# A change to a kernel

A Trainium2 kernel in Tile for eight cores. Each change is traced through the code before it is run; then its result is given, and at the end why.

## The inputs

From the reference program:

~~~python
kernel_name = 'mk_audio_tower_d1_tok_audfeat512_r4_4d97aa'
~~~

The reference program's inputs, by name, type and shape, before any split over the cores:

~~~text
x: bfloat16 [16, 750, 7]
L0_tok_W: bfloat16 [128, 4680]
L0_tok_b: bfloat16 [128]
L0_attn_W: bfloat16 [128, 128]
L0_ffn_router_w: bfloat16 [16, 128]
L0_ffn_router_b: bfloat16 [16]
L0_ffn_w1: bfloat16 [16, 512, 128]
L0_ffn_b1: bfloat16 [16, 512]
L0_ffn_w2: bfloat16 [16, 128, 512]
L0_ffn_b2: bfloat16 [16, 128]
~~~

## The kernel

This version passes the check below. Parts that the changes do not touch are left out, as marked.

~~~python
import concourse.bass as bass
import concourse.tile as tile
from concourse import mybir
F32 = mybir.dt.float32
BF16 = mybir.dt.bfloat16
U32 = mybir.dt.uint32
AF = mybir.ActivationFunctionType
OP = mybir.AluOpType
AX = mybir.AxisListType
T = 749
NT = 6
TS = 127
LAST = T - 5 * TS
EPS = 1e-5
ALPHA = 0.25
NB = 27
ND = 11
# ... lines 18 to 33 stand in the diff
            "L0_ffn_b1": (c8, None)}
def bc(ap, axis, n):
    a = ap.unsqueeze(axis)
    shape = list(a.shape)
    shape[axis] = n
    return a.broadcast_to(shape)
class _V:
    def __init__(self, t=None, tag=None):
        self.t, self.tag = t, tag
        self.writers, self.ops, self.slot = [], [], None
# ... lines 44 to 56 stand in the diff
        o = _Op()
        o.alts = dict(zip(eng.split("|"), dur)) if "|" in eng else None
        if o.alts:
            eng = eng.split("|")[0]
            dur = dur[0]
            if self.FLEX < 0:
                o.alts, fn = None, lambda f=fn, e=eng: f(e)
        o.eng, o.dur, o.fn, o.idx = eng, dur, fn, len(self.ops)
        o.lat = self.LAT[eng] if lat is None else lat
        o.deps, o.succ, o.alloc, o.vals, o.order = set(after) | set(behind), [], [], set(), set(behind)
        o.prio, o.table = self.bias, table
        for v in r:
            o.deps.update(v.writers)
        for v in w:
            if v.tag and not v.ops:
                o.alloc.append(v)
            elif v.tag:
                o.deps.add(v.ops[0])
            v.writers.append(o)
        for v in list(r) + list(w):
            if o not in v.ops:
                v.ops.append(o)
            o.vals.add(v)
        o.deps.discard(o)
        o.order -= set(after)
        for v in r:
            o.order.difference_update(v.writers)
        self.ops.append(o)
        return o
    def emit(self):
        for o in self.ops:
            o.left = len(o.deps)
            o.ready = 0.0
            o.end = None
            for d in o.deps:
                d.succ.append(o)
# ... lines 93 to 98 stand in the diff
            k = slot[1]
            return 0.0 if k is None else max([t for (b_, e_), t in used.items() if b_ == k and e_ != eng], default=0.0)
        def pick(tg, eng):
            return sorted((max(t, bank_free(x, eng)), t, q) for q, (t, x) in enumerate(free[tg]))
        eng_t = {}
        cand = {}
        def offer(o):
            for e in o.alts or (o.eng,):
                cand.setdefault(e, []).append(o)
        for o in self.ops:
            if not o.left:
                offer(o)
        order, table, switches = [], None, 0
        n = len(self.ops)
        while n:
            best = None
            for e, lst in cand.items():
                te = eng_t.get(e, 0.0)
                starts = []
                for o in lst:
                    s = max(te, o.ready)
                    if o.alts and any(max(eng_t.get(f, 0.0), o.ready) + d + (0.0 if e == o.eng else self.FLEX) < s + o.alts[e] for f, d in o.alts.items() if f != e):
                        continue
                    if o.table and table and o.table != table:
                        s += self.SWITCH if o.table == "G" else self.BACK
# ... lines 124 to 141 left out
                s, o = max((x for x in starts if x[0] <= smin + 0.02), key=lambda x: (x[1].prio, -x[1].idx))
                urgent = [x for x in starts if x[0] <= smin + min(self.HOLD, o.dur) and x[1].prio > o.prio + 400.0]
                if urgent:
                    s, o = min(urgent, key=lambda x: (x[0], -x[1].prio))
# ... lines 146 to 151 left out
            if o.alts:
                o.eng, o.dur, o.lat = e, o.alts[e], self.LAT[e]
            if o.table and table and o.table != table:
                s -= self.SWITCH if o.table == "G" else self.BACK
# ... lines 156 to 165 left out
            for v in o.vals:
                if v.slot is not None and v.slot[1] is not None:
                    used[v.slot[1], o.eng] = o.end + o.lat
            for q in o.succ:
                q.left -= 1
                q.ready = max(q.ready, o.end + (0.0 if o in q.order else o.lat))
                if not q.left:
                    offer(q)
            for v in o.vals:
                if v.slot is not None and all(q.end is not None for q in v.ops):
                    free[v.tag].append((max(q.end + q.lat for q in v.ops), v.slot))
# ... lines 177 to 179 left out
        self.span = max(o.end for o in self.ops)
        busy = {}
        for o in self.ops:
            busy[o.eng] = busy.get(o.eng, 0) + o.dur
        print("planned", self.span, switches, busy)
def kernel(tc, ins, outs):
# ... lines 186 to 190 left out
    with ExitStack() as es:
# ... lines 192 to 196 left out
        G = _Graph()
# ... lines 198 to 203 left out
        def V(name=None, shape=None, dt=BF16, tag=None):
            return _V(None if tag else sb(name, shape, dt), tag)
# ... lines 206 to 212 left out
        E = {"DVE": nc.vector, "POOL": nc.gpsimd, "ACT": nc.scalar}
        cp = {"DVE": nc.vector.tensor_copy, "POOL": nc.gpsimd.tensor_copy, "ACT": nc.scalar.copy}
        def pe(cols, n=1, f=1):
            return n * f * max(cols * 0.000513, 0.05)
        def dve(n, k=1.04):
            return 0.07 + n * k * 1e-3
        def act(n, bias=False):
            return (0.15 if bias else 0.05) + n * 0.83e-3
# ... lines 221 to 224 left out
        tagged("FT", 5, [128, 128]); tagged("x2T", 4, [128, 128]); tagged("xT", 6, [128, 128]); tagged("P", 2, [128, 6, 128]); tagged("PT", 3, [128, 6, 128])
        G.bias = 4000.0
        G.op("ACT", 1.3, lambda: nc.scalar.preload_act_table_set("natural_log_exp_and_others"))
        G.bias = 3000.0
# ... lines 229 to 234 left out
        def spdma(fn, r=(), w=(), lat=2.4, after=()):
            spq.append(G.op("SP", 0.38, fn, r=r, w=w, lat=lat, after=after, behind=spq[-1:]))
        if True:
            xz = [G.op("DVE", 0.05, lambda b=b: nc.vector.memset(xw[b].t[:], 0.0), w=[xw[b]]) for b in range(2)]
        for b in range(2):
# ... lines 240 to 246 left out
            if b == 0:
                spdma(lambda: nc.sync.dma_start(out=x0.t[:], in_=bc(x[:, 0, :], 0, 128)), w=[x0])
        spdma(lambda: nc.sync.dma_start(out=Wsb.t[:, 0:4680], in_=W[:, :]), w=[Wsb], lat=6.2)
        def load(name, shape, src_):
            v = V(name, shape)
            spdma(lambda: nc.sync.dma_start(out=v.t[:], in_=src_), w=[v], lat=6.3)
            return v
        Wa = load("Wa", [128, 128], ins["L0_attn_W"][:, :])
        tagged("wn", 2, [128, 8, 128])
        w1n, w2n = V(tag="wn"), V(tag="wn")
        spdma(lambda: nc.sync.dma_start(out=w1n.t[:].rearrange("p (e c) d -> p e c d", c=4), in_=ins["L0_ffn_w1"].rearrange("e (c p) d -> p e c d", p=128)), w=[w1n], lat=7.0)
        b1n = load("b1n", [8, 128], ins["L0_ffn_b1"][:, :].rearrange("e (c f) -> (e c) f", f=128))
        spdma(lambda: nc.sync.dma_start(out=w2n.t[:].rearrange("p (e c) d -> p e (c d)", c=4), in_=ins["L0_ffn_w2"].rearrange("e d f -> d e f")), w=[w2n], lat=7.1)
# ... lines 260 to 283 left out
        for c_, lim in ((0, TS), (1, LAST)):
            G.op("POOL", 0.2, lambda c_=c_, lim=lim: nc.gpsimd.affine_select(
                out=valid.t[:, c_:c_ + 1], in_=ones32.t[:, 0:1], pattern=[[0, 1]], compare_op=OP.is_ge,
                fill=0.0, base=lim - 1, channel_multiplier=-1), r=[ones32], w=[valid])
        G.op("POOL", 0.3, lambda: nc.gpsimd.affine_select(
            out=ident.t[:], in_=ones.t[:], pattern=[[1, 128]], compare_op=OP.is_equal, fill=0.0, base=0, channel_multiplier=-1), r=[ones], w=[ident])
# ... lines 290 to 292 left out
        G.op("DVE", 0.15, lambda: nc.vector.tensor_tensor(out=Uin.t[:], in0=Ust.t[:], in1=ident.t[:], op=OP.add), r=[Ust, ident], w=[Uin])
        G.op("DVE", 0.2, lambda: nc.vector.tensor_copy(E127.t[:], ident.t[:, 127:128].broadcast_to([128, 128])), r=[ident], w=[E127])
        G.op("DVE", 0.15, lambda: nc.vector.tensor_scalar(out=mqk.t[:], in0=Ust.t[:], scalar1=-1e30, scalar2=None, op0=OP.mult), r=[Ust], w=[mqk])
        warm = V(tag="m")
        keep, G.bias = G.bias, 0.0
# ... lines 298 to 302 left out
        G.bias = keep
        def outer(eng, o, a, v):
            n, k = a.shape[1], a.shape[2]
            eng.tensor_tensor(out=o, in0=bc(a, 3, 8), in1=bc(v, 2, k), op=OP.mult)
# ... lines 307 to 309 left out
        def startup(b):
# ... lines 311 to 326 left out
            G.op("POOL", 0.15, lambda: nc.gpsimd.tensor_scalar(out=S1.t[:, :, 0], in0=tio.t[:], scalar1=c749, scalar2=None, op0=OP.mult), r=[tio], w=[S1])
            G.op("POOL", 0.15, lambda: nc.gpsimd.tensor_scalar(out=dx.t[:, 0:5, 0], in0=valid.t[:, 0:1].broadcast_to([128, 5]), scalar1=c749, scalar2=None, op0=OP.mult), r=[valid], w=[dx])
            G.op("POOL", 0.15, lambda: nc.gpsimd.tensor_scalar(out=dx.t[:, 5:6, 0], in0=valid.t[:, 1:2], scalar1=c749, scalar2=None, op0=OP.mult), r=[valid], w=[dx])
            xt = xw[b]
            G.op("DVE", 0.12, lambda: nc.vector.tensor_tensor(out=dx.t[:, :, 1:8], in0=xt.t[:, :, 7:14], in1=xt.t[:, :, 0:7], op=OP.subtract), r=[xt], w=[dx])
            G.op("DVE", 0.12, lambda: nc.vector.tensor_tensor(out=S1.t[:, :, 1:8], in0=xt.t[:, :, 0:7], in1=bc(x0.t[:, b, :], 1, 6), op=OP.subtract), r=[xt, x0], w=[S1])
            G.op("DVE", 0.12, lambda: nc.vector.scalar_tensor_tensor(out=M1.t[:], in0=dx.t[:], scalar=0.5, in1=S1.t[:], op0=OP.mult, op1=OP.add), r=[dx, S1], w=[M1])
# ... lines 334 to 336 left out
            G.op("DVE", 0.12, lambda: nc.vector.scalar_tensor_tensor(out=Bv.t[:], in0=S1.t[:], scalar=0.5, in1=t1.t[:], op0=OP.mult, op1=OP.add), r=[S1, t1], w=[Bv])
            G.op("DVE", 0.12, lambda: nc.vector.scalar_tensor_tensor(out=Cv.t[:], in0=S1.t[:], scalar=1.0 / 6.0, in1=t2.t[:], op0=OP.mult, op1=OP.add), r=[S1, t2], w=[Cv])
# ... lines 339 to 342 left out
                G.op("DVE", 0.13, lambda i=i: nc.vector.tensor_tensor(
                    out=R.t[:, i, :], in0=(P2.t[:, 0, :] if i == 1 else R.t[:, i - 1, :]), in1=P2.t[:, i, :], op=OP.add),
                    r=[P2] + ([R] if i > 1 else []), w=[R])
# ... lines 346 to 348 left out
            G.op("DVE", dve(384), lambda: nc.vector.tensor_tensor(out=M2.t[:], in0=s2v(), in1=BD.t[:], op=OP.add), r=[s2, BD], w=[M2])
            G.op("DVE", dve(384), lambda: nc.vector.scalar_tensor_tensor(out=N2.t[:], in0=s2v(), scalar=0.5, in1=CD.t[:], op0=OP.mult, op1=OP.add), r=[s2, CD], w=[N2])
# ... lines 351 to 370 left out
                    G.op("DVE", 0.6, lambda: nc.vector.tensor_copy(v.t[0:mn], b3(pt.t)[0:mn]), r=[pt], w=[v])
# ... lines 372 to 374 left out
        def transpose_small(src, n, name):
            p_ = V(tag="s")
            d_ = V(name, [128, n])
            G.op("PE", pe(n), lambda: nc.tensor.transpose(b3(p_.t)[:, 0, 0:n], src.t[:], ident.t[0:n, 0:n]), r=[src, ident], w=[p_])
# ... lines 379 to 392 left out
        G.bias = 1500.0
        rsw, vw, vw2 = V("rsw", [128, 8], F32), V("vw", [128, 8], F32), V("vw2", [128, 8], F32)
        G.op("DVE", dve(1024), lambda: nc.vector.tensor_reduce(out=rsw.t[:], in_=w1n.t[:], axis=AX.X, op=OP.add), r=[w1n], w=[rsw])
        G.op("DVE", 0.07, lambda: nc.vector.scalar_tensor_tensor(out=vw.t[:], in0=rsw.t[:], scalar=-ALPHA, in1=b1T.t[:], op0=OP.mult, op1=OP.add), r=[rsw, b1T], w=[vw])
        G.op("DVE", 0.07, lambda: nc.vector.tensor_scalar(out=vw2.t[:], in0=vw.t[:], scalar1=1.0 / (128 * ALPHA), scalar2=None, op0=OP.mult), r=[vw], w=[vw2])
        G.op("POOL", pool(1024), lambda: nc.gpsimd.tensor_tensor(out=w1n.t[:], in0=w1n.t[:], in1=bc(vw2.t[:], 2, 128), op=OP.add), r=[w1n, vw2], w=[w1n])
        for half_ in range(2):
            def wtr(h):
                pt = V(tag="g")
                src = w1n if h == 0 else w2n
                def tr():
                    for q in range(8):
                        s_ = src.t[:, q, :]
                        nc.tensor.transpose(b3(pt.t)[:, q, :], s_, ident.t[:])
                G.op("PE", pe(128, 8), tr, r=[src, ident], w=[pt])
# ... lines 408 to 415 left out
        G.op("POOL", 3.0, gather_w, r=[wsh], w=[wall], lat=14.0)
        G.bias = 3000.0
        H = big.tile([128, 12, 128], F32, name="H")
        Y = [V(f"Y{n}", [128, 128], F32) for n in range(12)]
        Hv = [_V(H) for n in range(12)]
# ... lines 421 to 424 left out
        KT = [_V(KTt[n // 6]) for n in range(12)]
        K1 = [V(f"K1{n}", [128, 129]) for n in range(12)]
        Xrt = [sb(f"Xr{b}", [128, 6, 2, ROW]) for b in range(2)]
        Xrf = [t[:].bitcast(F32) for t in Xrt]
        x2 = [_V(Xrt[n // 6]) for n in range(12)]
        keep, G.bias = G.bias, 100.0
        for n in range(12):
            G.op("POOL", 0.1, lambda n=n: nc.gpsimd.tensor_copy(K1[n].t[:, 128:129], valid.t[:, 0:1]), r=[valid], w=[K1[n]])
        G.bias = keep
        def layer_norm(srcv, src, dstv, dst, nm, shift=0.0, on_pool=False, npool=False):
            sh = V(f"sh{nm}", [128, 1], F32)
            sh2 = V(f"sg{nm}", [128, 1], F32) if shift else sh
            st = V(f"st{nm}", [128, 6], F32)
            mv = V(f"mv{nm}", [128, 2], F32)
            ve = V(f"ve{nm}", [128, 1], F32)
            rs = V(f"rs{nm}", [128, 1], F32)
            G.op("DVE", 0.2, lambda: nc.vector.bn_stats(out=st.t[:], in_=src), r=[srcv], w=[st])
            G.op("DVE", 0.08, lambda: nc.vector.bn_aggr(out=mv.t[:], in_=st.t[:]), r=[st], w=[mv])
            if not on_pool:
                ln_op.append(G.op("ACT", 0.19, lambda: nc.scalar.activation(out=ve.t[:], in_=mv.t[:, 1:2], func=AF.Ln, bias=epst.t[:], scale=1.0), r=[mv, epst], w=[ve], table="E"))
                G.op("ACT", 0.1, lambda: nc.scalar.activation(out=rs.t[:], in_=ve.t[:], func=AF.Exp, scale=-0.5), r=[ve], w=[rs], table="E")
# ... lines 446 to 452 stand in the diff
                G.op("POOL", 0.35 if not shift else 0.5, lambda: nc.gpsimd.tensor_scalar(out=dst, in0=bc(src, 1, 2) if shift else src, scalar1=rs.t[:], scalar2=sh2.t[:], op0=OP.mult, op1=OP.add), r=[srcv, sh2, rs], w=[dstv])
                return
            G.op("ACT", 0.13 + act(128 * (2 if shift else 1), True), lambda: nc.scalar.activation(out=dst, in_=bc(src, 1, 2) if shift else src, func=AF.Identity, bias=sh2.t[:], scale=rs.t[:]), r=[srcv, sh2, rs], w=[dstv])
        def transpose_to(dstv, srcv, src=None):
            p_ = V(tag="s")
            G.op("PE", pe(128), lambda: nc.tensor.transpose(b3(p_.t)[:, 0, :], srcv.t[:] if src is None else src, ident.t[:]), r=[srcv, ident], w=[p_])
            G.op("ACT|DVE", (act(128), 0.135), lambda e_: cp[e_](dstv.t[:], b3(p_.t)[:, 0, :]), r=[p_], w=[dstv])
        OHa = [V(f"OHa{b}", [128, 6, 2, 16]) for b in range(2)]
        pfa = [V(f"pfa{b}", [128, 6, 2], F32) for b in range(2)]
        carry = {}
        GT, GTv = [V(f"GT{b}", [128, 768]) for b in range(2)], [[], []]
        keep, G.bias = G.bias, 100.0
        for b in range(2):
            G.op("POOL", 0.4, lambda b=b: nc.gpsimd.memset(GT[b].t[:], 0.0), w=[GT[b]])
        G.bias = keep
        sm_op, ln_op = [], []
        last = {}
        def token_tile(b, i):
# ... lines 471 to 474 left out
            last["P3"] = [G.op("DVE", dve(512), lambda: outer(nc.vector, P3.t[:].unsqueeze(1), M2.t[:, i:i + 1, :], dx.t[:, i:i + 1, :]), r=[M2, dx], w=[P3], behind=list(last.get("P3", ())) + list(last.get(f"o{n - AHEAD}", ())))]
# ... lines 476 to 486 left out
                G.op("DVE", 0.07, lambda: nc.vector.tensor_copy(nca.t[:], f3(m3.t)[:, :, 127]), r=[m3], w=[nca])
            else:
                ca = carry[b]
                def evac():
                    for c in range(4):
                        nc.scalar.activation(out=M3T.t[:, c, :], in_=f3(m3.t)[:, c, :], func=AF.Identity, bias=ca.t[:, c:c + 1], scale=1.0)
                G.op("ACT", 4 * act(128, True), evac, r=[m3, ca], w=[M3T])
                G.op("DVE", 0.07, lambda: nc.vector.tensor_tensor(out=nca.t[:], in0=f3(m3.t)[:, :, 127], in1=ca.t[:], op=OP.add), r=[m3, ca], w=[nca])
# ... lines 495 to 498 left out
            def half(hf):
# ... lines 500 to 506 left out
                G.op("DVE", dve(512), lambda: nc.vector.tensor_tensor(out=gp.t[:], in0=f3(g.t), in1=bc(dx.t[:, i, js], 2, 128), op=OP.mult), r=[g, dx], w=[gp])
# ... lines 508 to 513 left out
                G.op("POOL", 1.2, lambda: nc.gpsimd.tensor_tensor(out=gs.t[:], in0=gps[0].t[:], in1=gps[1].t[:], op=OP.add), r=gps, w=[gs])
# ... lines 515 to 524 left out
        def attn_tile(b, i):
# ... lines 526 to 528 left out
            layer_norm(Y[n], Y[n].t[:], xh[n], xh[n].t[:], f"a{n}", 0.0, n >= LNP, n >= NPL)
# ... lines 530 to 537 left out
            P, pt, PT, o_ = V(tag="P"), V(tag="t"), V(tag="PT"), V(tag="s")
# ... lines 539 to 547 left out
            G.op("PE", pe(128 * nk) + pe(128), mms, r=[xT[n], ident, mqk] + KT[b6:b6 + nk], w=[q[0] for q in scs] + [P])
            for gi, (sc, k0, kn) in enumerate(scs):
                G.op("DVE", dve(128 * kn), lambda gi=gi, sc=sc, kn=kn: nc.vector.tensor_reduce(out=mx.t[:, gi:gi + 1], in_=f3(sc.t)[:, 0:kn, :], axis=AX.XY, op=OP.max), r=[sc], w=[mx])
            if len(scs) == 1:
                G.op("DVE", 0.07, lambda: nc.vector.tensor_scalar(out=nm.t[:], in0=mx.t[:, 0:1], scalar1=-1.0, scalar2=None, op0=OP.mult), r=[mx], w=[nm])
            else:
                G.op("DVE", 0.07, lambda: nc.vector.tensor_scalar(out=nm.t[:], in0=mx.t[:, 0:1], scalar1=mx.t[:, 1:2], scalar2=-1.0, op0=OP.max, op1=OP.mult), r=[mx], w=[nm])
            for (sc, k0, kn) in scs:
                sm_op.append(G.op("ACT", act(128 * kn, True), lambda sc=sc, k0=k0, kn=kn: nc.scalar.activation(
                    out=P.t[:, k0:k0 + kn, :], in_=f3(sc.t)[:, 0:kn, :], func=AF.Exp, bias=nm.t[:], scale=1.0), r=[sc, nm], w=[P], table="E"))
            def mmt():
                for k in range(nk):
                    nc.tensor.transpose(b3(pt.t)[:, k, :], P.t[:, k, :], ident.t[:])
            G.op("PE", pe(128, nk), mmt, r=[P, ident], w=[pt, PT])
# ... lines 562 to 566 left out
            rs, hx = V(f"rsm{n}", [128, 1], F32), _V(H)
            G.op("DVE", 0.07, lambda: nc.vector.reciprocal(out=rs.t[:], in_=o_.t[:, 128:129]), r=[o_], w=[rs])
            G.op("POOL", 0.38, lambda: nc.gpsimd.tensor_tensor(out=H[:, n, :], in0=Y[n].t[:], in1=xh[n].t[:], op=OP.add), r=[Y[n], xh[n]], w=[hx])
            G.op("DVE", 0.263, lambda: nc.vector.scalar_tensor_tensor(out=H[:, n, :], in0=o_.t[:, 0:128], scalar=rs.t[:], in1=H[:, n, :], op0=OP.mult, op1=OP.add), r=[o_, rs, hx], w=[Hv[n]])
            xr = Xrt[b][:, i, 0, 0:128]
            layer_norm(Hv[n], H[:, n, :], x2[n], Xrt[b][:, i, :, 0:128], f"f{n}", ALPHA, n >= LNP, n >= NPL)
# ... lines 573 to 576 left out
            nm1, zz, e2, ee = V(f"nm1{n}", [128, 1], F32), V(f"zz{n}", [128, 1], F32), V(f"e2{n}", [128, 1], F32), V(f"ee{n}", [128, 16], F32)
            idf, OH, OHs = V(f"idf{n}", [128, 2], F32), _V(OHa[b].t), V(f"OHs{n}", [128, 16])
            pa, pr = V(f"pa{n}", [128, 16], F32), V(f"pr{n}", [128, 2, 16], F32)
            pf, pu = _V(pfa[b].t), V(f"pu{n}", [128, 2], U32)
            rk = V(tag="s")
            G.op("DVE", 0.09, lambda: nc.vector.tensor_tensor(out=L.t[:], in0=lg.t[:, 0:16], in1=rbB.t[:], op=OP.add), r=[lg, rbB], w=[L])
            G.op("DVE", 0.09, lambda: nc.vector.max(out=M.t[:], in_=L.t[:]), r=[L], w=[M])
            G.op("DVE", 0.09, lambda: nc.vector.max_index(out=I.t[:], in_max=M.t[:], in_values=L.t[:]), r=[M, L], w=[I])
            G.op("DVE|POOL", (0.07, 0.13), lambda e_: E[e_].tensor_scalar(out=nm1.t[:], in0=M.t[:, 0:1], scalar1=-1.0, scalar2=None, op0=OP.mult), r=[M], w=[nm1])
            G.op("ACT", 0.3, lambda: nc.scalar.activation(out=ee.t[:], in_=L.t[:], func=AF.Exp, bias=nm1.t[:], scale=1.0, accum_out=zz.t[:]), r=[L, nm1], w=[ee, zz], table="E")
            G.op("ACT", 0.19, lambda: nc.scalar.activation(out=e2.t[:], in_=M.t[:, 1:2], func=AF.Exp, bias=nm1.t[:], scale=1.0), r=[M, nm1, ee], w=[e2], table="E")
            g0 = _V(True)
            G.op("DVE", 0.07, lambda: nc.vector.reciprocal(out=Xrf[b][:, i, 0, 65:66], in_=zz.t[:]), r=[zz], w=[g0])
# ... lines 590 to 596 stand in the diff
            if i:
                G.op("DVE|POOL", (0.08, 0.14), lambda e_: E[e_].tensor_tensor(out=tot.t[:], in0=OHs.t[:], in1=prev.t[:], op=OP.add), r=[OHs, prev], w=[tot])
            seen[b] = tot
            def mrk():
                nc.tensor.matmul(rk.t[:, 0:16], lhsT=Ust.t[:], rhs=OHs.t[:], start=True, stop=(i == 0))
                if i:
                    nc.tensor.matmul(rk.t[:, 0:16], lhsT=ones.t[:], rhs=prev.t[:], start=False, stop=True)
            G.op("PE", 0.1, mrk, r=[Ust, ones, OHs] + ([prev] if i else []), w=[rk])
            G.op("DVE", 0.09, lambda: nc.vector.tensor_tensor(out=pa.t[:], in0=rk.t[:, 0:16], in1=ebase.t[:], op=OP.add), r=[rk, ebase], w=[pa])
            G.op("DVE|POOL", (0.1, 0.17), lambda e_: E[e_].tensor_tensor(out=pr.t[:], in0=OH.t[:, i], in1=bc(pa.t[:], 1, 2), op=OP.mult), r=[OH, pa], w=[pr])
            G.op("DVE", 0.1, lambda: nc.vector.tensor_reduce(out=pf.t[:, i], in_=pr.t[:], axis=AX.X, op=OP.add), r=[pr], w=[pf, pfa[b]])
            G.op("DVE|POOL", (0.13, 0.19), lambda e_: E[e_].tensor_scalar(out=pu.t[:], in0=pf.t[:, i], scalar1=padp.t[:, pc:pc + 1], scalar2=None, op0=OP.add), r=[pf, padp], w=[pu])
            def scatter(k):
                one = nc.gpsimd.indirect_dma_start(
                    out=Xs[b][:, :], out_offset=bass.IndirectOffsetOnAxis(ap=pu.t[:, k:k + 1], axis=0),
                    in_=Xrf[b][:, i, k, :], in_offset=None, bounds_check=NS * 128 - 1, oob_is_err=False)
                for other in done[b]:
                    tc.declare_no_dep(one.ins, other.ins, reason="the scatters of a sequence write distinct rows")
                done[b].append(one)
            for k in range(2):
                v = _V(Xs[b])
                G.op("POOL", 0.96, lambda k=k: scatter(k), r=[pu, x2[n], g0, meta[b], Xsv[b]], w=[v], lat=3.2)
                scv[b].append(v)
# ... lines 620 to 626 stand in the diff
            GTv[b].append(tv)
            G.bias = keep
            hi = TS if i < 5 else LAST
            if b and not i:
                return
            v = _V(Hd[b])
            G.op("SP", 0.38, lambda: nc.sync.dma_start(out=Hd[b][TS * i:TS * i + hi, :], in_=H[0:hi, n, :]), r=[Hv[n]], w=[v], lat=2.3)
            hdv[b].append(v)
        G.bias = 200.0
        iota16 = V("iota16", [128, 16], F32)
        ebase = V("ebase", [128, 16], F32)
        e6 = V("e6", [128, 16], F32)
        kio = V("kio", [128, 6], F32)
        jio = V("jio", [128, 1], F32)
        tokf = V("tokf", [128, 6], F32)
        padi = V("padi", [128, 2], F32)
        padp = V("padp", [128, 2], F32)
# ... lines 644 to 649 left out
        G.op("POOL", 0.2, lambda: nc.gpsimd.iota(iota16.t[:], pattern=[[1, 16]], base=0, channel_multiplier=0, **io), w=[iota16])
# ... lines 651 to 653 left out
        G.op("POOL", 0.2, lambda: nc.gpsimd.iota(jio.t[:], pattern=[[0, 1]], base=0, channel_multiplier=1, **io), w=[jio])
# ... lines 655 to 657 left out
        G.op("DVE", 0.1, lambda: nc.vector.tensor_copy(id32.t[:], ident.t[0:32, 0:32]), r=[ident], w=[id32])
        G.op("POOL", 2.7, lambda: nc.gpsimd.memset(zrow.t[:].bitcast(F32), 0.0), w=[zrow])
        for (pd, val) in ((padi, 100.0), (padp, 1.0e6)):
            G.op("POOL", 0.15, lambda pd=pd, val=val: nc.gpsimd.tensor_scalar(
                out=pd.t[:], in0=valid.t[:], scalar1=-val, scalar2=val, op0=OP.mult, op1=OP.add), r=[valid], w=[pd])
        ti, tm = V("ti", [128, 6], mybir.dt.int32), V("tm", [128, 6], mybir.dt.int32)
        tu, tn, tw = V("tu", [128, 6], F32), V("tn", [128, 6], F32), V("tw", [128, 6], F32)
        G.op("DVE", 0.08, lambda: nc.vector.tensor_scalar(out=tu.t[:], in0=tio.t[:], scalar1=127.0, scalar2=-127.0, op0=OP.max, op1=OP.add), r=[tio], w=[tu])
        G.op("DVE", 0.08, lambda: nc.vector.tensor_scalar(out=tw.t[:], in0=tio.t[:], scalar1=127.0, scalar2=1.0, op0=OP.min, op1=OP.add), r=[tio], w=[tw])
        G.op("DVE", 0.08, lambda: nc.vector.tensor_scalar(out=ti.t[:], in0=tu.t[:], scalar1=13108.0, scalar2=None, op0=OP.mult), r=[tu], w=[ti])
        G.op("DVE", 0.08, lambda: nc.vector.tensor_scalar(out=tm.t[:], in0=ti.t[:], scalar1=16, scalar2=None, op0=OP.arith_shift_right), r=[ti], w=[tm])
        G.op("DVE", 0.08, lambda: nc.vector.scalar_tensor_tensor(out=tn.t[:], in0=tm.t[:], scalar=-639.0, in1=tw.t[:], op0=OP.mult, op1=OP.add), r=[tm, tw], w=[tn])
        G.op("DVE", 0.08, lambda: nc.vector.scalar_tensor_tensor(out=tokf.t[:], in0=tu.t[:], scalar=128.0, in1=tn.t[:], op0=OP.mult, op1=OP.add), r=[tu, tn], w=[tokf])
        Xs = [nc.dram_tensor(f"xslots{b}", [NS * 128, ROW // 2], F32) for b in range(2)]
        Hd = [nc.dram_tensor(f"hres{b}", [752, 128], F32) for b in range(2)]
        Xsv = [_V(Xs[b]) for b in range(2)]
        meta = [_V(Xrt[b]) for b in range(2)]
        scv, hdv, done, seen = [[], []], [[], []], [[], []], {}
        zf = lambda: zrow.t[:].bitcast(F32)
        FR = NS * ROW // 2
        for b in range(2):
            for c0 in range(0, FR, 3072):
                spdma(lambda b=b, c0=c0, c1=min(FR, c0 + 3072): nc.sync.dma_start(
                    out=Xs[b][:, :].rearrange("(p j) r -> p (j r)", p=128)[:, c0:c1], in_=zf()[:, 0:c1 - c0]), r=[zrow], w=[Xsv[b]], lat=14.0)
            z7 = _V(Hd[b])
            spdma(lambda b=b: nc.sync.dma_start(out=Hd[b][749:752, :], in_=zf()[0:3, 0:128]), r=[zrow], w=[z7])
            hdv[b].append(z7)
            for k in range(2):
                G.op("POOL", 0.12, lambda b=b, k=k: nc.gpsimd.tensor_copy(Xrf[b][:, :, k, 64], tokf.t[:]), r=[tokf], w=[meta[b]])
        Xg = [V(f"Xg{b}", [128, NB, ROW // 2], F32) for b in range(2)]
        Xgv = [[_V(Xg[b].t) for j in range(NB)] for b in range(2)]
# ... lines 689 to 692 left out
        H2ab = _V(True)
        pcu = V("pcu", [128, 12], U32)
# ... lines 695 to 698 left out
        def blocks(b):
            tot = seen[b]
            rk = V(tag="s")
            cmp_, nb = V(f"cmp{b}", [128, 16, 5], F32), V(f"nb{b}", [128, 16], F32)
            cb, cx, val = V(f"cb{b}", [128, 16], F32), V(f"cx{b}", [128, 16], F32), V(f"val{b}", [128, 16], F32)
            l1, l0, oh, pv = [V(f"{q}{b}", [32, 16], F32) for q in ("bl1", "bl0", "boh", "bpv")]
            ea, un, sm = V(f"ea{b}", [32, 2], F32), V(f"un{b}", [32, 1], F32), V(f"sm{b}", [32, 1], F32)
            tp = V(tag="s")
            P = slice(0, 32)
            G.op("PE", 0.06, lambda: nc.tensor.matmul(rk.t[:, 0:16], lhsT=ones.t[:], rhs=tot.t[:], start=True, stop=True), r=[ones, tot], w=[rk])
            G.op("DVE", 0.17, lambda: nc.vector.tensor_tensor(out=cmp_.t[:], in0=bc(rk.t[:, 0:16], 2, 5), in1=bc(kio.t[:, 1:6], 1, 16), op=OP.is_gt), r=[rk, kio], w=[cmp_])
            G.op("DVE", 0.17, lambda: nc.vector.tensor_reduce(out=nb.t[:], in_=cmp_.t[:], axis=AX.X, op=OP.add), r=[cmp_], w=[nb])
# ... lines 711 to 724 stand in the diff
            G.op("PE", 0.4, mt, r=[ea, id32], w=[tp])
            G.op("DVE", 0.08, lambda: nc.vector.tensor_scalar(out=be[b][0].t[:], in0=tp.t[0:1, 0:ND], scalar1=15.0, scalar2=float(WE), op0=OP.min, op1=OP.mult), r=[tp], w=[be[b][0]])
            G.op("DVE", 0.08, lambda: nc.vector.tensor_scalar(out=be[b][1].t[:], in0=tp.t[0:1, 32:32 + ND], scalar1=float(NS - 1), scalar2=128.0, op0=OP.min, op1=OP.mult), r=[tp], w=[be[b][1]])
            v = _V(True)
            rg = {}
            keep, G.bias = G.bias, G.bias if b == 0 else 0.0
            for g in range(4):
                G.op("SP", 0.38, lambda g=g: nc.sync.dma_start(
                    out=Xg[b].t[:, 4 * g:4 * g + 4, :],
                    in_=Xs[b][0:96 * 128, :].rearrange("(e q p) r -> p q e r", q=6, p=128)[:, 0, 4 * g:4 * g + 4, :]),
                    r=scv[b], w=Xgv[b][4 * g:4 * g + 4], lat=2.4)
            def ld():
                _, vals = nc.values_load_multi_w_load_instructions(
                    be[b][1].t[0:1, 0:ND], engines=[mybir.EngineType.SP], min_val=0, max_val=(NS - 1) * 128,
                    skip_runtime_bounds_check_because="clamped above")
                for j, q in enumerate(vals):
                    rg[j] = q
            G.op("SP", 0.7, ld, r=[be[b][1]], w=[v])
            for j in range(ND):
                G.op("SP", 0.46, lambda j=j: nc.sync.dma_start(out=Xg[b].t[:, 16 + j, :], in_=Xs[b][bass.ds(rg[j], 128), :]),
                     r=[v] + scv[b], w=[Xgv[b][16 + j]], lat=2.3)
            G.bias = keep
            if b == 0:
                q1, q3 = V(f"q1{b}", [128, 12, 16], F32), V(f"q3{b}", [128, 16], F32)
                q0, q2, q4, q5, q6, q7 = [V(f"q{z}_{b}", [128, 12], F32) for z in range(6)]
# ... lines 750 to 759 stand in the diff
                G.op("DVE|POOL", (0.08, 0.14), lambda e_: E[e_].tensor_tensor(out=pcu.t[:], in0=q6.t[:], in1=q7.t[:], op=OP.add), r=[q6, q7], w=[pcu])
                pv_ = _V(pcd)
                G.op("SP", 0.38, lambda: nc.sync.dma_start(out=pcd[:, :].rearrange("(i p) k -> p i k", p=TS), in_=pcu.t[0:TS, :].rearrange("p (i k) -> p i k", k=2)), r=[pcu], w=[pv_], lat=3.0)
                G.op("SP", 0.38, lambda: nc.sync.dma_start(out=pcm.t[0:125, :], in_=pcd[0:750, :].rearrange("(m c) k -> m (c k)", c=6)), r=[pv_, pcm], w=[pcm], lat=2.5)
            spd = lambda fn, r, w: G.op("SP", 0.38, fn, r=r, w=w, lat=2.5)
            if b == 0:
                spd(lambda: nc.sync.dma_start(out=H2[b].t[0:125, :], in_=Hd[b][0:750, :].rearrange("(p c) o -> p (c o)", c=6)), hdv[b] + [H2[b]], [H2[b]])
                return
            spd(lambda: nc.sync.dma_start(out=H2[b].t[0:125, 128:768], in_=Hd[b][127:752, :].rearrange("(p c) o -> p (c o)", c=5)), hdv[b] + [H2[b]], [H2ab])
        tagged("xTm", 3, [128, 4, 128]); tagged("hT", 3, [128, 4, 128]); tagged("ys", 2, [128, 128]); tagged("y4", 2, [128, 4, 128]); tagged("Sel", 3, [128, 768])
        mine = [V(tag="wn") for b in range(2)]
        mine2 = [mine[1], V(tag="wn")]
        minef = lambda b: mine[b].t[:].rearrange("p q d -> p (q d)")[:, 0:768]
        flat = lambda v: v.t[:].rearrange("p q d -> p (q d)")
        every = [V(tag="e12") for b in range(2)]
        wallf = wall.t[:].rearrange("p r f -> p (r f)")
        def experts(b):
# ... lines 777 to 789 left out
            v = rv = _V(True)
# ... lines 791 to 802 left out
            def block(j):
# ... lines 804 to 827 left out
                G.op("DVE", dve(128), lambda: nc.vector.tensor_scalar(out=yst(), in0=y.t[:, 0:128], scalar1=Xgf[:, j, 65:66], scalar2=None, op0=OP.mult), r=[y, Xgv[b][j]], w=[ys])
                if (b == 0 or j < 16) and (j % 4 == 3 or j == NB - 1):
                    v = _V(Yd)
                    nj = j % 4 + 1
                    G.op("SP", 0.38, lambda: nc.sync.dma_start(
                        out=Yd[b][128 * (j + 1 - nj):128 * j + 128, :].rearrange("(q p) o -> p q o", p=128), in_=ys.t[:, 0:nj, :]), r=[ys], w=[v], lat=2.3)
# ... lines 834 to 836 left out
                s0 = 128
                last["Sel"] = [G.op("DVE", 0.285, lambda: nc.vector.tensor_scalar(out=Sel.t[:, s0:768], in0=iotok.t[:, s0:768], scalar1=Xgf[:, j, 64:65], scalar2=None, op0=OP.is_equal), r=[iotok, Xgv[b][j]], w=[Sel], behind=last.get("Sel", ()))]
                is_ = (4, 5, 1, 2, 3)
                def mc():
                    for i in is_:
                        nc.tensor.matmul(sub(i), lhsT=Sel.t[:, 128 * i:128 * i + 128], rhs=yst(), start=False, stop=(j == NB - 1 and i in (3, 5)))
                G.op("PE", pe(128, len(is_)), mc, r=[Sel, ys, accA, accB], w=[accA, accB])
            part = lambda c0, c1: every[b].t[:, 8 * c0:8 * c1].rearrange("p (r f) -> p r f", r=8)
            def send(cols, src, dst):
                def go():
                    outs_ = [part(c0, c1) for c0, c1 in cols]
                    with tc.collective(replica_groups=[list(range(8))], shared_outs=outs_, sems=len(cols)) as cc:
                        sems = cc.sems
# ... lines 850 to 856 stand in the diff
                per, first, np_, rest = (6, 0, 124, 5) if b == 0 else ((1, 0, 127, 0) if c0 == 0 else (5, 126, 124, 2))
                base = ov.offset + (2 * r0 + b) * T * 128 + first * 128 + c0
                if not tail:
                    G.op(nme, 0.38, lambda: eng.dma_start(out=bass.AP(ov.tensor, base, [[per * 128, np_], [2 * T * 128, rn], [1, c1 - c0]]), in_=part(c0, c1)[0:np_, r0:r0 + rn, :]), r=[e_], lat=2.5)
                    return
                end = 128 * (rest + (b and 1))
                w_ = min(c1, end) - c0
# ... lines 864 to 870 stand in the diff
                G.op("DVE", 0.1, lambda: nc.vector.tensor_reduce(out=r0.t[:], in_=r1.t[:], axis=AX.X, op=OP.add), r=[r1], w=[r0])
                G.op("DVE", 0.08, lambda: nc.vector.scalar_tensor_tensor(out=r2.t[:], in0=r0.t[:], scalar=-640.0, in1=pfa[b].t[:, 0], op0=OP.mult, op1=OP.add), r=[r0, pfa[b]], w=[r2])
                G.op("PE", 0.07, lambda: nc.tensor.matmul(pb.t[:, 0:128], lhsT=GT[b].t[:, 0:128], rhs=b2b.t[:], start=True, stop=True), r=GTv[b] + [b2b], w=[pb])
                G.op("DVE", 0.26, lambda: nc.vector.tensor_tensor(out=H[:, 6, :], in0=H[:, 6, :], in1=pb.t[:, 0:128], op=OP.add), r=[hC, pb], w=[hC])
                yv = [_V(yc.t) for _ in range(2)]
                for k in range(2):
                    G.op("POOL", 0.96, lambda k=k: nc.gpsimd.indirect_dma_start(
                        out=yc.t[:, k, :], out_offset=None, in_=Yd[1][:, :],
                        in_offset=bass.IndirectOffsetOnAxis(ap=r2.t[:, k:k + 1], axis=0)), r=[r2] + ydv, w=[yv[k]], lat=2.5)
                G.op("DVE", dve(128), lambda: nc.vector.tensor_tensor(out=H[:, 6, :], in0=H[:, 6, :], in1=yc.t[:, 0, :], op=OP.add), r=[hC, yv[0]], w=[hC])
                G.op("DVE", dve(128), lambda: nc.vector.tensor_tensor(out=flat(mC)[:, 0:128], in0=H[:, 6, :], in1=yc.t[:, 1, :], op=OP.add), r=[hC, yv[1]], w=[mC])
                send([(0, 128)], [mC], [eC])
                store(0, 128, 0, 8, "SP", eC)
# ... lines 884 to 887 left out
            if b == 0:
                yg = V("yg", [128, 12, 128])
                ygv = [_V(yg.t) for _ in range(6)]
                h0 = [_V(H2[0].t) for _ in range(6)]
                def gat(i):
                    pb = V(tag="s")
                    hc = lambda: H2[0].t[:, 128 * i:128 * i + 128]
                    G.op("PE", 0.07, lambda: nc.tensor.matmul(pb.t[0:125, 0:128], lhsT=GT[b].t[:, 0:750].rearrange("p (m c) -> p c m", c=6)[:, i, :], rhs=b2b.t[:], start=True, stop=True), r=GTv[b] + [b2b], w=[pb])
                    G.op("DVE", 0.26, lambda: nc.vector.tensor_tensor(out=hc()[0:125], in0=hc()[0:125], in1=pb.t[0:125, 0:128], op=OP.add), r=[H2[0], pb], w=[h0[i]])
                    for k in range(2):
                        G.op("POOL", 0.96, lambda k=k: nc.gpsimd.indirect_dma_start(
                            out=yg.t[:, 2 * i + k, :], out_offset=None, in_=Yd[0][:, :],
                            in_offset=bass.IndirectOffsetOnAxis(ap=pcm.t[:, 2 * i + k:2 * i + k + 1], axis=0)), r=[pcm] + ydv, w=[ygv[i]], lat=2.5)
                    G.op("DVE", dve(128), lambda: nc.vector.tensor_tensor(out=hc(), in0=hc(), in1=yg.t[:, 2 * i, :], op=OP.add), r=[h0[i], ygv[i]], w=[h0[i]])
                    G.op("DVE", dve(128), lambda: nc.vector.tensor_tensor(out=minef(0)[:, 128 * i:128 * i + 128], in0=hc(), in1=yg.t[:, 2 * i + 1, :], op=OP.add), r=[h0[i], ygv[i]], w=[mine[b]])
                for i in range(6):
                    gat(i)
            if b == 0:
                eA = _V(True)
# ... lines 907 to 911 left out
            eA, eB = _V(True), _V(True)
            mB, mA = mine2
            G.bias += 50.0
            G.op("DVE", dve(256), lambda: nc.vector.tensor_tensor(out=flat(mB)[:, 512:768], in0=accB.t[:, 0:256], in1=H2[b].t[:, 512:768], op=OP.add), r=[accB, H2[b], H2ab], w=[mB])
            G.bias -= 50.0
            G.op("DVE", dve(384), lambda: nc.vector.tensor_tensor(out=flat(mA)[:, 128:512], in0=accA.t[:, 0:384], in1=H2[b].t[:, 128:512], op=OP.add), r=[accA, H2[b], H2ab], w=[mA])
            send([(512, 768), (128, 512)], [mB, mA], [eB, eA])
            for c0, c1, e_ in ((512, 768, eB), (128, 512, eA)):
                store(c0, c1, 0, 4, "SP", e_)
                store(c0, c1, 4, 4, "ACT", e_)
                store(c0, c1, 0, 8, "SP", e_, 1)
        for b in range(2):
            G.bias = 2000.0 - BSEQ * b
            for i in range(NT):
                G.bias = 2000.0 - BSEQ * b - XT * i
                token_tile(b, i)
                G.bias = 2000.0 - BSEQ * b - XA * i + X0
                attn_tile(b, i)
            G.bias = 2000.0 - BSEQ * b
            blocks(b)
        for b in range(2):
            G.bias = 500.0 * (1 - b)
# ... lines 934 to 937 left out
~~~

## The check

Each version is built for the chip and then run in the instruction-level simulator with its race detector on. The run must end, and the outputs must be finite and agree with the reference within bounds. A version can fail by a data race, a semaphore race, a deadlock, NaN or inf, wrong values, a read of memory that it has not written, or a refusal by the build. The simulator fills memory that was never written with NaN and refuses most reads of bytes that still belong to an earlier tile. Tile gives a tile its slot at its first write; tiles of one tag take their slots in the order in which the code first writes them, while other ready work may be reordered; a deadlock over slots is found when the kernel is built.

## Change 1, to the kernel above

~~~diff
--- before.py
+++ after.py
@@ -18,16 +18,16 @@
 ROW = 132
 NS = 97
 WE = 1024
-AHEAD = 6
+AHEAD = 7
 LNP = 8
-XT = 0.0
-XA = 0.0
-X0 = 20.0
+XT = 0
+XA = 0
+X0 = 40
 BANKS = (("g", 3), ("a", 2), ("s", 3))
 WARM = 14
 GSP = 0
-NPL = 6
-BSEQ = 60
+NPL = 8
+BSEQ = 80
 def input_shard_spec():
     c8 = ("core_a", "core_b", "hbm")
     return {"x": (c8, None, None), "L0_ffn_w1": (c8, None, None), "L0_ffn_w2": (c8, None, None),
@@ -44,13 +44,15 @@
 class _Op:
     __slots__ = ("eng", "dur", "fn", "lat", "deps", "succ", "vals", "alloc", "prio", "path", "end", "left", "ready", "idx", "order", "table", "alts")
 class _Graph:
-    HOLD = 0.0
-    FLEX = -1
-    BACK = 1
+    HOLD = 0
+    FLEX = 0.2
+    JIT = 1
+    SEED = 19198
+    BACK = 0.5
     SWITCH = 1
     LAT = {"PE": 0.2, "DVE": 0.13, "ACT": 0.15, "POOL": 0.13, "SP": 0.1}
     def __init__(self):
-        self.ops, self.slots, self.bias = [], {}, 0.0
+        self.ops, self.slots, self.bias, self.lcg = [], {}, 0.0, self.SEED
     def tag(self, name, tiles, banks=None):
         self.slots[name] = list(zip(tiles, banks or [None] * len(tiles)))
     def op(self, eng, dur, fn, r=(), w=(), lat=None, after=(), behind=(), table=None):
@@ -93,6 +95,9 @@
         for o in reversed(self.ops):
             o.path = max([s.path + (0.0 if o in s.order else o.lat) for s in o.succ], default=0.0) + o.dur
             o.prio += o.path
+            if self.JIT:
+                self.lcg = (self.lcg * 1103515245 + 12345) % 2147483648
+                o.prio += self.JIT * (self.lcg / 2147483648.0 - 0.5)
         free = {k: [(0.0, t) for t in ts] for k, ts in self.slots.items()}
         used = {}
         def bank_free(slot, eng):
@@ -446,7 +451,7 @@
             else:
                 G.op("DVE|POOL", (0.07, 0.13), lambda e_: E[e_].tensor_scalar(out=ve.t[:], in0=mv.t[:, 1:2], scalar1=EPS, scalar2=None, op0=OP.add), r=[mv], w=[ve])
                 G.op("POOL", 0.5, lambda: nc.gpsimd.tensor_tensor(out=rs.t[:], in0=ve.t[:], in1=nhalf.t[:], op=OP.pow), r=[ve, nhalf], w=[rs])
-            G.op("DVE|POOL", (0.07, 0.13), lambda e_: E[e_].scalar_tensor_tensor(out=sh.t[:], in0=mv.t[:, 0:1], scalar=-1.0, in1=rs.t[:], op0=OP.mult, op1=OP.mult), r=[mv, rs], w=[sh])
+            G.op("DVE|POOL", (0.07, 0.13), lambda e_: E[e_].tensor_scalar(out=sh.t[:], in0=mv.t[:, 0:1], scalar1=rs.t[:], scalar2=-1.0, op0=OP.mult, op1=OP.mult), r=[mv, rs], w=[sh])
             if shift:
                 G.op("DVE|POOL", (0.07, 0.13), lambda e_: E[e_].tensor_scalar(out=sh2.t[:], in0=sh.t[:], scalar1=shift, scalar2=None, op0=OP.add), r=[sh], w=[sh2])
             if npool:
@@ -590,7 +595,7 @@
             G.op("DVE|POOL", (0.07, 0.13), lambda e_: E[e_].tensor_tensor(out=Xrf[b][:, i, 1, 65:66], in0=Xrf[b][:, i, 0, 65:66], in1=e2.t[:], op=OP.mult), r=[g0, e2], w=[g0])
             pc = 1 if i == 5 else 0
             G.op("DVE|POOL", (0.13, 0.19), lambda e_: E[e_].tensor_scalar(out=idf.t[:], in0=I.t[:, 0:2], scalar1=padi.t[:, pc:pc + 1], scalar2=None, op0=OP.add), r=[I, padi], w=[idf])
-            G.op("DVE|POOL", (0.1, 0.17), lambda e_: E[e_].tensor_tensor(out=OH.t[:, i], in0=bc(idf.t[:], 2, 16), in1=bc(iota16.t[:], 1, 2), op=OP.is_equal), r=[idf, iota16], w=[OH, OHa[b]])
+            G.op("DVE", 0.1, lambda: nc.vector.tensor_tensor(out=OH.t[:, i], in0=bc(idf.t[:], 2, 16), in1=bc(iota16.t[:], 1, 2), op=OP.is_equal), r=[idf, iota16], w=[OH, OHa[b]])
             G.op("DVE|POOL", (0.08, 0.14), lambda e_: E[e_].tensor_tensor(out=OHs.t[:], in0=OH.t[:, i, 0], in1=OH.t[:, i, 1], op=OP.add), r=[OH], w=[OHs])
             prev = seen.get(b)
             tot = OHs if i == 0 else V(f"OHt{n}", [128, 16])
@@ -620,7 +625,7 @@
             gt1, ge, gp_ = V(f"gt1{n}", [128, 16], F32), V(f"ge{n}", [128, 16]), V(tag="s")
             keep, G.bias = G.bias, 300.0
             G.op("DVE|POOL", (0.08, 0.14), lambda e_: E[e_].tensor_scalar(out=gt1.t[:], in0=OH.t[:, i, 0], scalar1=Xrf[b][:, i, 0, 65:66], scalar2=None, op0=OP.mult), r=[OH, g0], w=[gt1])
-            G.op("DVE|POOL", (0.09, 0.15), lambda e_: E[e_].scalar_tensor_tensor(out=ge.t[:], in0=OH.t[:, i, 1], scalar=Xrf[b][:, i, 1, 65:66], in1=gt1.t[:], op0=OP.mult, op1=OP.add), r=[OH, g0, gt1], w=[ge])
+            G.op("DVE", 0.09, lambda: nc.vector.scalar_tensor_tensor(out=ge.t[:], in0=OH.t[:, i, 1], scalar=Xrf[b][:, i, 1, 65:66], in1=gt1.t[:], op0=OP.mult, op1=OP.add), r=[OH, g0, gt1], w=[ge])
             G.op("PE", 0.07, lambda: nc.tensor.transpose(b3(gp_.t)[0:16, 0, :], ge.t[:], ident.t[:]), r=[ge, ident], w=[gp_])
             tv = _V(GT[b].t)
             G.op("ACT|DVE", (act(128), 0.135), lambda e_: cp[e_](GT[b].t[0:16, TS * i:TS * i + (TS if i < 5 else LAST)], b3(gp_.t)[0:16, 0, 0:(TS if i < 5 else LAST)]), r=[gp_, GT[b]], w=[tv])
@@ -711,14 +716,14 @@
             G.op("DVE", 0.12, lambda: nc.vector.tensor_tensor_scan(out=cb.t[:], data0=ones16.t[:], data1=nb.t[:], initial=0.0, op0=OP.mult, op1=OP.add), r=[ones16, nb], w=[cb])
             G.op("DVE|POOL", (0.08, 0.14), lambda e_: E[e_].tensor_tensor(out=cx.t[:], in0=cb.t[:], in1=nb.t[:], op=OP.subtract), r=[cb, nb], w=[cx])
             G.op("DVE|POOL", (0.08, 0.14), lambda e_: E[e_].tensor_tensor(out=val.t[:], in0=e6.t[:], in1=cx.t[:], op=OP.subtract), r=[e6, cx], w=[val])
-            G.op("DVE|POOL", (0.08, 0.14), lambda e_: E[e_].tensor_scalar(out=l1.t[:], in0=cb.t[P, :], scalar1=jio.t[P, :], scalar2=None, op0=OP.is_le), r=[cb, jio], w=[l1])
-            G.op("DVE|POOL", (0.08, 0.14), lambda e_: E[e_].tensor_scalar(out=l0.t[:], in0=cx.t[P, :], scalar1=jio.t[P, :], scalar2=None, op0=OP.is_le), r=[cx, jio], w=[l0])
+            G.op("DVE", 0.08, lambda: nc.vector.tensor_scalar(out=l1.t[:], in0=cb.t[P, :], scalar1=jio.t[P, :], scalar2=None, op0=OP.is_le), r=[cb, jio], w=[l1])
+            G.op("DVE", 0.08, lambda: nc.vector.tensor_scalar(out=l0.t[:], in0=cx.t[P, :], scalar1=jio.t[P, :], scalar2=None, op0=OP.is_le), r=[cx, jio], w=[l0])
             G.op("DVE|POOL", (0.08, 0.14), lambda e_: E[e_].tensor_tensor(out=oh.t[:], in0=l0.t[:], in1=l1.t[:], op=OP.subtract), r=[l0, l1], w=[oh])
             G.op("DVE", 0.08, lambda: nc.vector.tensor_tensor(out=pv.t[:], in0=oh.t[:], in1=val.t[P, :], op=OP.mult), r=[oh, val], w=[pv])
             G.op("DVE", 0.09, lambda: nc.vector.tensor_reduce(out=ea.t[:, 0:1], in_=l1.t[:], axis=AX.X, op=OP.add), r=[l1], w=[ea])
             G.op("DVE", 0.09, lambda: nc.vector.tensor_reduce(out=sm.t[:], in_=pv.t[:], axis=AX.X, op=OP.add), r=[pv], w=[sm])
-            G.op("DVE|POOL", (0.07, 0.13), lambda e_: E[e_].tensor_scalar(out=un.t[:], in0=cb.t[P, 15:16], scalar1=jio.t[P, :], scalar2=float(NS - 1), op0=OP.is_le, op1=OP.mult), r=[cb, jio], w=[un])
-            G.op("DVE|POOL", (0.07, 0.13), lambda e_: E[e_].tensor_scalar(out=ea.t[:, 1:2], in0=sm.t[:], scalar1=jio.t[P, :], scalar2=un.t[:], op0=OP.add, op1=OP.max), r=[sm, un, jio], w=[ea])
+            G.op("DVE", 0.07, lambda: nc.vector.tensor_scalar(out=un.t[:], in0=cb.t[P, 15:16], scalar1=jio.t[P, :], scalar2=float(NS - 1), op0=OP.is_le, op1=OP.mult), r=[cb, jio], w=[un])
+            G.op("DVE", 0.07, lambda: nc.vector.tensor_scalar(out=ea.t[:, 1:2], in0=sm.t[:], scalar1=jio.t[P, :], scalar2=un.t[:], op0=OP.add, op1=OP.max), r=[sm, un, jio], w=[ea])
             def mt():
                 for q in range(2):
                     nc.tensor.matmul(tp.t[0:1, 32 * q:32 * q + 32], lhsT=ea.t[:, q:q + 1], rhs=id32.t[:], start=True, stop=True)
@@ -750,10 +755,10 @@
                 oh_ = lambda: OHa[b].t[:].rearrange("p i k e -> p (i k) e")
                 G.op("DVE|POOL", (0.27, 0.45), lambda e_: E[e_].tensor_tensor(out=q1.t[:], in0=oh_(), in1=bc(iota16.t[:], 1, 12), op=OP.mult), r=[OHa[b], iota16], w=[q1])
                 G.op("DVE", 0.27, lambda: nc.vector.tensor_reduce(out=q0.t[:], in_=q1.t[:], axis=AX.X, op=OP.add), r=[q1], w=[q0])
-                G.op("DVE|POOL", (0.08, 0.14), lambda e_: E[e_].scalar_tensor_tensor(out=q4.t[:], in0=q0.t[:], scalar=-768.0, in1=pfa[b].t[:].rearrange("p i k -> p (i k)"), op0=OP.mult, op1=OP.add), r=[q0, pfa[b]], w=[q4])
-                G.op("DVE|POOL", (0.08, 0.14), lambda e_: E[e_].tensor_scalar(out=q5.t[:], in0=q4.t[:], scalar1=128.0, scalar2=128.0, op0=OP.is_ge, op1=OP.mult), r=[q4], w=[q5])
-                G.op("DVE|POOL", (0.08, 0.14), lambda e_: E[e_].scalar_tensor_tensor(out=q6.t[:], in0=q0.t[:], scalar=128.0, in1=q4.t[:], op0=OP.mult, op1=OP.add), r=[q0, q4], w=[q6])
-                G.op("DVE|POOL", (0.08, 0.14), lambda e_: E[e_].scalar_tensor_tensor(out=q3.t[:], in0=cx.t[:], scalar=15.0, in1=iota16.t[:], op0=OP.add, op1=OP.subtract), r=[cx, iota16], w=[q3])
+                G.op("DVE", 0.08, lambda: nc.vector.scalar_tensor_tensor(out=q4.t[:], in0=q0.t[:], scalar=-768.0, in1=pfa[b].t[:].rearrange("p i k -> p (i k)"), op0=OP.mult, op1=OP.add), r=[q0, pfa[b]], w=[q4])
+                G.op("DVE", 0.08, lambda: nc.vector.tensor_scalar(out=q5.t[:], in0=q4.t[:], scalar1=128.0, scalar2=128.0, op0=OP.is_ge, op1=OP.mult), r=[q4], w=[q5])
+                G.op("DVE", 0.08, lambda: nc.vector.scalar_tensor_tensor(out=q6.t[:], in0=q0.t[:], scalar=128.0, in1=q4.t[:], op0=OP.mult, op1=OP.add), r=[q0, q4], w=[q6])
+                G.op("DVE", 0.08, lambda: nc.vector.scalar_tensor_tensor(out=q3.t[:], in0=cx.t[:], scalar=15.0, in1=iota16.t[:], op0=OP.add, op1=OP.subtract), r=[cx, iota16], w=[q3])
                 G.op("DVE|POOL", (0.27, 0.45), lambda e_: E[e_].tensor_tensor(out=q1.t[:], in0=oh_(), in1=bc(q3.t[:], 1, 12), op=OP.mult), r=[OHa[b], q3, q0, q1], w=[q1])
                 G.op("DVE", 0.27, lambda: nc.vector.tensor_reduce(out=q2.t[:], in_=q1.t[:], axis=AX.X, op=OP.add), r=[q1], w=[q2])
                 G.op("DVE|POOL", (0.08, 0.14), lambda e_: E[e_].tensor_tensor(out=q7.t[:], in0=q5.t[:], in1=q2.t[:], op=OP.mult), r=[q5, q2], w=[q7])
@@ -850,7 +855,7 @@
                         inc = [cc.remote_dma_broadcast_einops(o_, flat(m_)[:, c0:c1], remote_sem=sm_, repeat="R p f -> S p R f") for (c0, c1), o_, m_, sm_ in zip(cols, outs_, src, sems)]
                         for o_, sm_, n_ in zip(outs_, sems, inc):
                             cc.wait_inc(sm_, n_, acquire=[o_])
-                G.op("POOL", 3.0, go, r=src, w=[every[b]] + dst, lat=6.0)
+                G.op("POOL", 0.8 + 0.0057 * sum(c1 - c0 for c0, c1 in cols), go, r=src, w=[every[b]] + dst, lat=0.2)
             ov = out[:, :, :]
             def store(c0, c1, r0, rn, nme, e_, tail=0):
                 eng = nc.sync if nme == "SP" else nc.scalar
@@ -864,7 +869,7 @@
                 if w_ > 0:
                     G.op(nme, 0.38, lambda: eng.dma_start(out=bass.AP(ov.tensor, base + np_ * per * 128, [[per * 128, 1], [2 * T * 128, rn], [1, w_]]), in_=part(c0, c1)[np_:np_ + 1, r0:r0 + rn, 0:w_]), r=[e_], lat=2.5)
             def early():
-                mC, eC, yc, pb = V(tag="wn"), _V(True), V("yc", [128, 2, 128]), V(tag="s")
+                mC, eC, yc, pb = V("mC", [128, 1, 128]), _V(True), V("yc", [128, 2, 128]), V(tag="s")
                 r1, r0, r2 = V("r1", [128, 2, 16], F32), V("r0", [128, 2], F32), V("r2", [128, 2], U32)
                 hC = Hv[6]
                 G.op("DVE", 0.1, lambda: nc.vector.tensor_tensor(out=r1.t[:], in0=OHa[b].t[:, 0], in1=bc(iota16.t[:], 1, 2), op=OP.mult), r=[OHa[b], iota16], w=[r1])
~~~

### Trace

1. The diff, hunk by hunk.
- Constants: `AHEAD` 6→7, `X0` 20→40, `NPL` 6→8, `BSEQ` 60→80. `XT`, `XA` and `X0` become ints.
- `_Graph`: `HOLD` 0, `FLEX` -1→0.2, new `JIT` and `SEED`, `BACK` 1→0.5, `self.lcg` in `__init__`.
- `emit`: adds a pseudo-random term to `o.prio`.
- `layer_norm`: `sh` becomes a two-scalar `tensor_scalar`.
- Router: the `OH` compare is pinned to DVE.
- Gates: `ge` is pinned to DVE.
- `blocks`: `l1`, `l0`, `un`, `ea[:,1:2]` pinned to DVE, then `q4`, `q5`, `q6`, `q3`.
- `send`: only planned duration and latency.
- `early`: `mC` leaves tag "wn" for its own SBUF tile `[128, 1, 128]`.

2. `FLEX`. Before, `if self.FLEX < 0: o.alts, fn = None, lambda f=fn, e=eng: f(e)` bound every alternative to its first engine. At 0.2 the branch is skipped, `o.alts` survives, and `fn` must be called with an engine. `pick` chooses, then `o.eng, o.dur, o.lat = e, o.alts[e], self.LAT[e]` runs. For "DVE|POOL" with `(0.07, 0.13)`, `dict(zip(...))` gives {"DVE": 0.07, "POOL": 0.13}, and `dur = dur[0]` leaves 0.07. The call of `o.fn` is in the omitted lines, so nothing is concluded from it. Converted ops have dropped both the tuple and the `e_` parameter: `G.op("DVE", 0.1, lambda: ...)`. No pinned op keeps a stale `e_`, since each now writes `nc.vector` directly.

3. Can a remaining POOL alternative touch PSUM? The Trainium skill's PSUM page says GpSimd cannot access PSUM at all.
- `nm1` reads `M`; `idf` reads `I` and `padi`; `OHs` reads `OH`; `tot` reads `OHs` and `prev`; `pr` reads `OH` and `pa`; `pu` reads `pf` and `padp`; `gt1` reads `OH` and `Xrf`.
- `cx`, `val`, `oh`, `q1`, `q7`, `pcu` read named SBUF values.
- PSUM readers `pa` (`rk`), `cmp_` (`rk`), `L` (`lg`) and the `be` writes (`tp`) are plain "DVE".
- The "ACT|DVE" copies read `p_` or `gp_`, and both engines may read PSUM and write SBUF.
No printed alternative gives POOL a PSUM operand.

4. Are the remaining POOL forms legal? Their forms are `tensor_tensor` with add, subtract or mult, and `tensor_scalar` with add or mult. Fixed POOL ops already use those: `S1` multiplies by an immediate, the `npool` path uses `scalar1=rs.t[:], scalar2=sh2.t[:]`, and `H` is a `tensor_tensor` add. The four `scalar_tensor_tensor` alternatives `sh`, `ge`, `q4`/`q6`, `q3` are rewritten or pinned. The compares `OH`, `l1`, `l0`, `un`, `q5` and the `max` in `ea` are pinned as well. Dtypes: `idf` reads an index tile into fp32; `pu` and `pcu` write U32 from exact small integers, with padding 1.0e6, below 2^24. `pr` and `q1` mix bf16 one-hots with fp32. The Trainium skill does not give a rule against mixed dtypes there; a fp32 ordinary path holds these integers exactly.

5. `sh`. Old: `(mean * -1) * rs`. New: `tensor_scalar(in0=mv[:,0:1], scalar1=rs, scalar2=-1.0, mult, mult)` is `(mean * rs) * -1`. Shapes are [128,1] throughout; sign and magnitude agree. `r=[mv, rs]` names both reads. `sh2` for `shift=0.25` still reads `sh`.

6. `NPL` 8, `LNP` 8. For n = 6, 7, previously `npool` was true and the final affine ran on POOL; now it is the ACT Identity with bias and scale, exactly as for n = 0..5. For n = 8..11 both flags stay true. `rs` for n = 6, 7 still comes from Ln/Exp, so its writer is unchanged. Operands: `sh2` and `rs` [128,1] fp32, in SBUF.

7. `AHEAD` 7. `last.get(f"o{n - AHEAD}", ())` for n = 6 was `o0`; now it is `o-1`, hence empty. n = 7 gives `o0`, n = 11 gives `o4`. The edge is one removed wait per tile in the plan. Does it protect data? It is passed in `behind`, a planning order whose latency is dropped by `o in q.order`; the writer/reader protection of `P3` on the machine is Tile's. Python-side ordering of successive `P3` writes remains by `last["P3"]`.

8. Jitter. LCG: 19198·1103515245+12345 mod 2^31, then ±0.5 on priority. Does it break topology? `offer` is called only when `q.left` reaches 0, so priority changes only the order among ready ops. A missing graph edge would matter now. Candidates:
- `q1` is written twice: the second lists `q0` and `q1`, so the first reduction precedes.
- Gates: second slot lists `g0`, `e2`; the scatter lists `pu, x2[n], g0, meta[b], Xsv[b]`.
- `GT`: each strip lists `GT[b]` after memset.
- `early` overwrites `H[:, 6, :]`, which `layer_norm` reads: the write needs `GTv[b]`, which follows `OH`, which follows the logits from `x2`.
- `K1` column 128 versus matmul readers: one value `K1[n]`, so its readers collect both writers printed.
Each closes by its `r=` list.

9. Can the plan stall over slots? "wn" has two slots: `w1n`, `w2n`, then `mine[0]`, `mine[1]`, `mine2[1]`. Formerly `mC` made one more. `mine2[1]` must await a release, with `mine[0]` freed after its send. Removing `mC` lowers demand. For "g", "a", "s" the handling of allocation sits in lines 124-141, omitted; no printed line shows a circular hold.

10. `mC`. `V("mC", [128, 1, 128])` is bf16, 256 bytes per partition. `flat(mC)` turns "p q d" into 128 columns; the write is `[:, 0:128]`, and `send([(0, 128)], [mC], [eC])` reads `[:, 0:128]`. The writer is the DVE add with `w=[mC]`, listed before the read under that name. Columns 0..127 are all written on 128 partitions. The add's inputs, `H[:, 6, :]` and `yc`, are unchanged.

11. `send`. Durations: 0.8 + 0.0057·128 = 1.53 for `early`, 0.8 + 0.0057·640 = 4.45 for the last. The body, `sems=len(cols)` and `cc.wait_inc(sm_, n_, acquire=[o_])` do not change. With `lat` 0.2, the stores are planned sooner, so SP may sit waiting. Could that close a cycle? Stores list `e_`, hence are emitted after the send; all engine queues are projections of one topological emission, the same on all eight cores. No wait goes backward in it.

12. POOL chains. The skill warns that consecutive Pool instructions do not order the Q7 cores. The moved ops are per-partition, core by core on 16 partitions, and Tile places the semaphores for read-after-write. `scatter` reads `pu` from a POOL producer, `r=[pu, ...]`; access tracking still covers it, and `declare_no_dep` names only the scatter pairs.

13. Weighing. The riskiest new access is the engine switch: POOL now executing the small router ops, closed by the SBUF operands of step 3 and by pinning the compares and `scalar_tensor_tensor` forms. Residual risk lies in the hidden call and slot code, and in a jittered order exposing an unlisted edge. Nothing printed fails, so the forecast is a pass.

Verdict before the run: it passes the check (chance of passing: 77 in 100).

### Result

The version was refused by the build.

~~~text
AssertionError: tensor_tensor on nc.gpsimd: an integer add needs in0, in1 and out of one dtype, got dt.float32, dt.float32 and dt.uint32 (neuron-cc: NCC_EBIR028 "Integer TensorTensor operation add requires matching dtypes for all operands"); convert first, or use nc.vector.tensor_tensor
~~~

## Trying a fix

The message says that a `tensor_tensor` add on `nc.gpsimd` has two float32 inputs and a uint32 output, which the build refuses because an integer add needs one dtype throughout. Among the printed flexible operations only the one that writes `pcu` fits: `q6` and `q7` are `F32`, `pcu` is `U32`, and the operation is `OP.add`. `FLEX` going from -1 to 0.2 set it off: before, `o.alts` became None and `DVE` was bound; now the plan may hand this line to `POOL`. Step 4 accepted it by value range and overlooked the dtype rule. The repair must keep this add on `nc.vector`, which the message permits, as the diff did for `q4`, `q5` and `q6`. A conversion would cost another operation. `pu` and `idf` also meet integers but are `tensor_scalar`; the other printed flexible `tensor_tensor` operations write float tiles.

~~~diff
--- before.py
+++ after.py
@@ -763,5 +763,5 @@
                 G.op("DVE", 0.27, lambda: nc.vector.tensor_reduce(out=q2.t[:], in_=q1.t[:], axis=AX.X, op=OP.add), r=[q1], w=[q2])
                 G.op("DVE|POOL", (0.08, 0.14), lambda e_: E[e_].tensor_tensor(out=q7.t[:], in0=q5.t[:], in1=q2.t[:], op=OP.mult), r=[q5, q2], w=[q7])
-                G.op("DVE|POOL", (0.08, 0.14), lambda e_: E[e_].tensor_tensor(out=pcu.t[:], in0=q6.t[:], in1=q7.t[:], op=OP.add), r=[q6, q7], w=[pcu])
+                G.op("DVE", 0.08, lambda: nc.vector.tensor_tensor(out=pcu.t[:], in0=q6.t[:], in1=q7.t[:], op=OP.add), r=[q6, q7], w=[pcu])
                 pv_ = _V(pcd)
                 G.op("SP", 0.38, lambda: nc.sync.dma_start(out=pcd[:, :].rearrange("(i p) k -> p i k", p=TS), in_=pcu.t[0:TS, :].rearrange("p (i k) -> p i k", k=2)), r=[pcu], w=[pv_], lat=3.0)
~~~

With `pcu` bound to `DVE`, no printed flexible `tensor_tensor` has an integer output, so this refusal should go. Operands, values and tiles stay the same, and no memory is added. The plan changes slightly, because one operation loses its alternative. The remaining risk is a fault that the refusal hid, in the jittered order, in the later collectives or in a `tensor_scalar` with an integer operand on `POOL`. That risk is moderate, and a pass is the likelier outcome. Chance of passing: 82 in 100.

The patched version passed the check.

The run confirms the cause and cures the fault for the check: the refusal is gone and no second fault appears. The patched version was not run on a chip. The patch gives up only POOL as an alternative for the `pcu` add. That `idf` meets integers is a guess, since no printed line declares `I`. `pu`, a flexible `tensor_scalar` writing `U32`, stays flexible; the run does not show which engine it got.

## Why change 1 failed

The rule comes from the message: on gpsimd an integer `tensor_tensor` add needs in0, in1 and out of one dtype. The Trainium skill's GPSIMD page describes the exact integer add there in the same terms, with both inputs and the output of one 32-bit integer dtype. Before the change, `if self.FLEX < 0` with `FLEX = -1` bound every "DVE|POOL" line to its first name, so this add never met Pool's rule.

On a chip. The build refuses this version, so no program exists and nothing reaches a chip.

The trace in hindsight. Step 4 went wrong. It reached the operand, "`pu` and `pcu` write U32 from exact small integers", and closed it on value range. It assumed that a Pool add with an integer output is treated like an fp32 one. The GPSIMD page ties the exact integer add to one 32-bit integer dtype for inputs and output, which marks integer Pool adds as a case to check against the declarations. The diff pins `q4`, `q5`, `q6` and `q3` yet leaves `pcu` flexible. The patched version passed with that one line pinned. Step 4's count of four `scalar_tensor_tensor` alternatives is also wrong: `sh`, `ge`, `q4`, `q6` and `q3` are five. Its "Fixed POOL ops already use those" goes too far: the printed fixed `tensor_tensor` operations on POOL are adds and the `pow`, and none of them subtracts or multiplies.

Step 2 was right that the alternatives survive, but its "`pick` chooses" is false: `pick(tg, eng)` sorts the free slots of a tag, and the engine comes from the loop `for e, lst in cand.items()`. Step 7's "one removed wait per tile" is wrong: only the edge of n = 6 goes, and those of n = 7 to 11 each move back by one tile. Step 8's "Each closes by its `r=` list" claims more than it tests: the `K1` readers stand in no printed line, and of its "both writers printed" only the copy into column 128 is printed. Step 9 puts `mine2[1]` behind a release of `mine[0]`; the printed code does not show which tile's slot it takes. Step 13's "Nothing printed fails" falls with step 4, since the `pcu` line is printed.

To carry over. When a change lets dormant "DVE|POOL" alternatives take effect, check every remaining alternative's in0, in1 and out dtypes against Pool's rules; a `tensor_tensor` add from F32 inputs into a U32 tile is refused there.
